# A change to a kernel

A Trainium2 kernel in raw Bass. Each change is traced through the code before it is run; then its result is given, and at the end why.

## The inputs

From the reference program:

~~~python
kernel_name = 'mk_adj_preln_d2_adj_64_a04720'
_drawn_inputs = setup_inputs
def setup_inputs(seed: int = 0):
    np.random.seed(seed)
    _w = jnp.asarray
    def _rec_inputs():
        import jax
        import jax.numpy as jnp
        _gk = jax.random.key(seed)
        x = -0.000929 + 1 * jax.random.normal(jax.random.fold_in(_gk, 1), (8192, 64), jnp.float32)
        _a = jax.random.bernoulli(jax.random.fold_in(_gk, 2), 0.00195312, (8192, 8192))
        _a = jnp.logical_or(_a, jnp.eye(8192, dtype=bool))
        _af = _a.astype(jnp.float32)
        _af = _af * jax.random.uniform(jax.random.fold_in(_gk, 3), (8192, 8192), jnp.float32, 0.05, 1)
        adj = _af
        return x, adj
    x, adj = _rec_inputs()
    def _L0_gnn_setup():
        import jax, jax.numpy as jnp
        import numpy as np
        N = 16384
        F = 64
        O = 64
        key = jax.random.key(seed)
        k1, k2, k3 = jax.random.split(key, 3)
        features = jax.random.normal(k1, (N, F), dtype=jnp.float32)
        adj = jax.random.uniform(k2, (N, N), dtype=jnp.float32)
        W = jax.random.normal(k3, (O, 2 * F), dtype=jnp.float32)
        return {'features': features, 'adj': adj, 'W': W}
    _L0_gnn_all = _L0_gnn_setup()
    _L0_gnn_in = {k: v for k, v in _L0_gnn_all.items() if k in ('W', )}
    del _L0_gnn_all
    def _L1_gnn_setup():
        import jax, jax.numpy as jnp
        import numpy as np
        N, D_IN, D_OUT = (8192, 64, 64)
        MAX_NEIGH = 100
        DECAY = 0.5
        key = jax.random.key(seed)
        k1, k2, k3, k4 = jax.random.split(key, 4)
        stdv = 1.0 / np.sqrt(D_OUT)
        inputs = {'input': jax.random.normal(k1, (N, D_IN), dtype=jnp.float32), 'adj': jax.random.randint(k2, (N, N), 0, 2).astype(jnp.float32), 'weight': jax.random.uniform(k3, (D_IN, D_OUT), minval=-stdv, maxval=stdv, dtype=jnp.float32), 'bias': jax.random.uniform(k4, (D_OUT,), minval=-stdv, maxval=stdv, dtype=jnp.float32)}
        return inputs
    _L1_gnn_all = _L1_gnn_setup()
    _L1_gnn_in = {k: v for k, v in _L1_gnn_all.items() if k in ('weight', 'bias', )}
    del _L1_gnn_all
    return {
        "x": x,
        "adj": adj,
        "L0_gnn_W": _L0_gnn_in["W"],
        "L1_gnn_weight": _L1_gnn_in["weight"],
        "L1_gnn_bias": _L1_gnn_in["bias"],
    }
def setup_inputs(seed=0):
    import zlib
    import numpy as np
    out = dict(_drawn_inputs(seed))
    spreads = {}
    factors = {'L1_gnn_bias': 4.366}
    for name, (base, spread) in spreads.items():
        noise = np.random.default_rng([zlib.crc32(name.encode()), seed]).standard_normal(out[name].shape)
        drawn = base * np.exp(spread * noise) if base else spread * noise
        out[name] = jnp.asarray(drawn.astype(out[name].dtype))
    for name, factor in factors.items():
        out[name] = (out[name] * factor).astype(out[name].dtype)
    return out
~~~

## The kernel

This version passes the check below. Parts that the changes do not touch are left out, as marked.

~~~python
from contextlib import ExitStack
import concourse.bass as bass
from concourse import mybir
ALU = mybir.AluOpType
ACT = mybir.ActivationFunctionType
AX_X = mybir.AxisListType.X
RMAX = bass.bass_isa.ReduceOp.max
F32 = mybir.dt.float32
BF16 = mybir.dt.bfloat16
F16 = mybir.dt.float16
U8 = mybir.dt.uint8
I16 = mybir.dt.int16
P = 128
F = 64
CHUNK = 512
STRIP = 2 * CHUNK
TILES = STRIP // P
GROUP = 4
SLOTS = 4
MAX_NEIGH = 100
EPS = 1e-5
SUPPORT_SCALE = 512.0
LO_SCALE = 2048.0
CODE_UNIT = 128.0
UNSCALE = 2.0 ** (127 - MAX_NEIGH) / SUPPORT_SCALE
PE_SUMS = 1
DVE_SHARE = 2560
def build_program(nc, x_t, adj_t, w_t, weight, bias, out_t):
    strips, groups = adj_t.shape[0], adj_t.shape[1]
    tiles = groups * GROUP
    blocks = groups // SLOTS
    assert groups % SLOTS == 0 and blocks >= 2 and strips >= 2 and tiles == strips * TILES
    ends = [tiles * e // 64 for e in (64, 56, 48, 32, 16, 0)]
    pieces = [(ends[q + 1], ends[q]) for q in range(5)]
    def direct_blocks(s):
        return min(blocks - 1, s * TILES // (GROUP * SLOTS))
    runs = []
    for s in range(strips):
        if s > 1 and direct_blocks(s) == runs[-1][2]:
            runs[-1][1] = s + 1
        else:
            runs.append([s, s + 1, direct_blocks(s), sum(blocks - direct_blocks(q) for q in range(s)),
                         sum(direct_blocks(q) for q in range(s))])
    stored_total = sum(blocks - direct_blocks(s) for s in range(strips))
    direct_total = sum(direct_blocks(s) for s in range(strips))
    BLOCK_TILES = GROUP * SLOTS
    def loop(engine, first, end, body):
        if end - first == 1:
            body(first)
        elif end > first:
            with engine.Fori(first, end) as i:
                body(i)
    codes = nc.dram_tensor("codes", (strips * groups, P, GROUP * STRIP), U8, kind="Internal").ap()
    adj_groups = adj_t.rearrange("s g p c -> (s g) p c")
    with ExitStack() as ctx:
        def sb(name, shape, dt):
            return ctx.enter_context(nc.sbuf_tensor(name, shape, dt))
        def psum(name):
            return ctx.enter_context(nc.psum_tensor(name, [P, CHUNK], F32))
        def sem(name):
            return ctx.enter_context(nc.semaphore(name))
# ... lines 62 to 72 left out
        neigh_t = sb("neigh_t", [P, CHUNK], F32)
# ... lines 74 to 76 left out
        t_a = sb("t_a", [P, TILES, F], F32)
        t_b = sb("t_b", [P, TILES, F], F32)
        t_c = sb("t_c", [P, TILES, F], F32)
# ... lines 80 to 93 left out
        rank_ps = [psum("rank_a"), psum("rank_b")]
        l0_ps = psum("l0")
        tr_ps = psum("tr")
        agg_ps = psum("agg")
        sup_ps = psum("sup")
        part_ps = ctx.enter_context(nc.psum_tensor("part", [P, STRIP], F32))
        lin_ps = tr_ps[:]
        deg_ps = sup_ps[:, 0:TILES]
        x_in = [sem(f"x_in{q}") for q in range(len(pieces))]
        par_in = sem("par_in")
        adj_in = [sem(f"adj_in{g}") for g in range(SLOTS)]
        hs_in = sem("hs_in")
        code_out = [sem(f"code_out{g}") for g in range(SLOTS)]
        code_in = [sem(f"code_in{g}") for g in range(SLOTS)]
        out_done = sem("out_done")
        sp_waits = sem("sp_waits")
        pool_chain = sem("pool_chain")
        consts = sem("consts")
        wmax_part = sem("wmax_part")
        wmax_all = sem("wmax_all")
        h_ready = sem("h_ready")
# ... lines 115 to 136 left out
        part_ready = sem("part_ready")
# ... lines 138 to 141 left out
        dve_step = sem("dve_step")
        dec_dve = sem("dec_dve")
        dec_act = sem("dec_act")
        l1_done = sem("l1_done")
        o_act = sem("o_act")
        o_dve = sem("o_dve")
        fin_ps = sem("fin_ps")
        y_ready = sem("y_ready")
        feat_o = [neigh_t, deg_part[:, 0:CHUNK]]
        def mask_at(g, k):
            return mask[:, g % 2, k, :]
        block = ctx.enter_context(nc.Block())
        @block.sync
        def _(sp):
            def wait(semaphore, count):
                sp.wait_ge(semaphore, count)
                sp.sem_inc(sp_waits, 1)
# ... lines 159 to 169 left out
            def load_block(s, b):
                for g in range(SLOTS):
                    n = s * groups + b * SLOTS + g
                    wait(mask_ready, n - SLOTS + 1)
                    if not isinstance(n, int) or n >= SLOTS + PE_SUMS:
                        wait(deg_added, n - SLOTS + 1 - PE_SUMS)
                    wait(l0_done, n - SLOTS + 1)
                    sp.dma_start(adj[:, g, :], adj_groups[n]).then_inc(adj_in[g], 16)
            load_block(0, 1)
            sp.wait_ge(h_ready, len(pieces))
            sp.dma_start(h_strip[:], h_all[:, 0:TILES, :]).then_inc(hs_in, 16)
            loop(sp, 2, blocks, lambda b: load_block(0, b))
            with sp.Fori(1, strips) as s:
                load_block(s, 0)
                wait(ht_ps, s)
                sp.dma_start(h_strip[:], h_all[:, bass.ds(s * TILES, TILES), :]).then_inc(hs_in, 16)
                loop(sp, 1, blocks, lambda b: load_block(s, b))
            total = strips * groups
            def load_codes(s, b, stored, before, prefetch):
                for g in range(SLOTS):
                    m = (before + b) * SLOTS + g
                    if prefetch:
                        last = total - SLOTS + g + 1
                        sp.wait_ge(mask_ready, last)
                        sp.wait_ge(deg_added, last - PE_SUMS)
                        sp.wait_ge(l0_done, last)
                    else:
                        wait(dec_dve, m - SLOTS + 1)
                        if not isinstance(m, int) or m >= 2 * SLOTS:
                            wait(dec_act, m + 1 - 2 * SLOTS)
                    sp.dma_start(adj[:, g, 0:STRIP].bitcast(U8), codes[s * groups + (stored * SLOTS - 1 - g) - b * SLOTS]
                                 ).then_inc(code_in[g], 16)
            def store_out(s):
                wait(y_ready, s + 1)
                sp.dma_start(out_t[:, bass.ds(s * TILES, TILES), :], t_a[:]).then_inc(out_done, 16)
            for q in range(SLOTS):
                sp.wait_ge(code_out[q], 16 * blocks)
            load_codes(0, 0, blocks, 0, True)
            load_codes(0, 1, blocks, 0, False)
            loop(sp, 2, blocks, lambda b: load_codes(0, b, blocks, 0, False))
            for q in range(SLOTS):
                sp.wait_ge(code_out[q], 16 * stored_total)
            for s0, s1, direct, stored0, _ in runs[1:]:
                stored = blocks - direct
                def codes_of(s):
                    before = (s - s0) * stored + stored0
                    load_codes(s, 0, stored, before, False)
                    loop(sp, 1, stored, lambda b: load_codes(s, b, stored, before, False))
                    store_out(s - 1)
                loop(sp, s0, s1, codes_of)
            store_out(strips - 1)
            sp.wait_ge(out_done, 16 * strips)
        @block.gpsimd
        def _(pool):
            steps = [0]
            def link(ins):
                steps[0] += 1
                ins.then_inc(pool_chain, 1)
                pool.wait_ge(pool_chain, steps[0])
            def diagonal(t, value, base):
                link(nc.gpsimd.affine_select(out=t, in_=t, compare_op=ALU.not_equal, fill=value, base=base,
                                             pattern=[[-1, t.shape[1]]], channel_multiplier=1))
            link(nc.gpsimd.memset(here[:], -1.0))
            link(nc.gpsimd.affine_select(out=here[:], in_=here[:], compare_op=ALU.is_gt, fill=0.0, base=0,
                                         pattern=[[-1, P]], channel_multiplier=1))
            diagonal(here[:], float(MAX_NEIGH), 0)
            link(nc.gpsimd.memset(carry[:], -1.0))
            link(nc.gpsimd.affine_select(out=carry[:], in_=carry[:], compare_op=ALU.is_gt, fill=0.0, base=0,
                                         pattern=[[1, P]], channel_multiplier=-1))
            diagonal(carry[:], -1.0 - MAX_NEIGH, 0)
            for matrix in (zeros, w1, w2, wn, ident, half_ones):
                link(nc.gpsimd.memset(matrix[:], 0.0))
            diagonal(ident[:], 1.0, 0)
            link(nc.gpsimd.memset(ones[:], 1.0))
            for half in range(2):
                link(nc.gpsimd.memset(half_ones[half * F:half * F + F, half:half + 1], 1.0))
            link(nc.gpsimd.memset(merge[:], 0.0))
            diagonal(merge[:], UNSCALE, 0)
            diagonal(merge[:], UNSCALE / LO_SCALE, -F)
            nc.gpsimd.nop().then_inc(consts, 1)
            pool.wait_ge(wmax_part, 1)
            nc.gpsimd.partition_all_reduce(wm[:, 3:4], wm[:, 2:3], P, RMAX).then_inc(wmax_all, 1)
        @block.tensor
        def _(pe):
            def rank(s, b, g, k, first, start):
                n = s * groups + b * SLOTS + g
                step = 2 * (GROUP * n + k)
                if k == 0:
                    pe.wait_ge(mask_ready, n + 1)
                for c in range(2):
                    cols = slice(c * CHUNK, (c + 1) * CHUNK)
                    if not (first and start):
                        pe.wait_ge(relu_done, step + c - 1)
                    if not start:
                        prev = mask_at(g, k - 1) if k else mask_at(g + 1, GROUP - 1)
                        nc.tensor.matmul(rank_ps[c][:], carry[:], prev[:, cols], start=False, stop=True,
                                         skip_group_check=True)
                    nc.tensor.matmul(rank_ps[c][:], here[:], mask_at(g, k)[:, cols], start=start, stop=True,
                                     skip_group_check=True).then_inc(rank_done, 1)
            def l0(s, b, g, k, first, start, opening_sums):
                n = s * groups + b * SLOTS + g
                if k == 0:
                    pe.wait_ge(adj_in[g], 16 * (s * blocks + b + 1))
                    pe.wait_ge(h_moved, n + 1)
                if start and not first:
# ... lines 275 to 286 left out
            def half_of(t):
                return slice(F * (t // 4), F * (t // 4) + F)
            def in_half(t):
                return slice((t % 4) * P, (t % 4 + 1) * P)
            def end_products(s):
                pe.wait_ge(hs_in, 16 * s)
                for t in range(TILES):
                    ins = nc.tensor.matmul(tr_ps[half_of(t), in_half(t)], h_strip[:, t, :], ident[:], start=True, stop=True)
                ins.then_inc(ht_ps, 1)
                pe.wait_ge(neigh_ready, s)
                for t in range(TILES):
                    ins = nc.tensor.matmul(agg_ps[:, t * F:(t + 1) * F], neigh_t[:, in_half(t)],
                                           w2[:, t // 4, :], start=True, stop=True)
                ins.then_inc(agg_done, 1)
# ... lines 301 to 317 left out
            def end_h1t(s):
                pe.wait_ge(h1_ready, s)
                for t in range(TILES):
                    ins = nc.tensor.matmul(tr_ps[half_of(t), in_half(t)], t_c[:, t, :], ident[:], start=True, stop=True)
                ins.then_inc(h1t_ps, 1)
            def end_support(s):
                pe.wait_ge(h1t_ready, s)
                for t in range(TILES):
                    ins = nc.tensor.matmul(sup_ps[:, t * F:(t + 1) * F], feat_t[:, in_half(t)], wn[:, t // 4, :],
                                           start=True, stop=True)
                ins.then_inc(sup_done, 1)
            def end_partial(s):
                pe.wait_ge(part_ready, s)
                for t in range(TILES):
                    ins = nc.tensor.matmul(tr_ps[:, t * F:(t + 1) * F], partial_t[:, t * P:(t + 1) * P], merge[:],
                                           start=True, stop=True)
                ins.then_inc(part_done, 1)
            end_at = {(0, 0): [end_products], (0, 2): [end_linear], (2, 1): [end_h1t], (2, 3): [end_support, end_partial]}
            def open_sums(s):
                if not isinstance(s, int) or s > 0:
                    pe.wait_ge(part_ready, s)
                for c in range(2):
                    nc.tensor.matmul(part_ps[:, c * CHUNK:(c + 1) * CHUNK], zeros[:, 0:P], zeros[:],
                                     start=True, stop=True, skip_group_check=True).then_inc(part_used, 1)
            def l1_direct(s, b, g, k):
                step = 2 * (GROUP * (s * groups + b * SLOTS + g) + k)
                parts = support_of(b * -BLOCK_TILES + (tiles - 1 - g * GROUP - k))
                for c in range(2):
                    cols = slice(c * CHUNK, (c + 1) * CHUNK)
                    pe.wait_ge(relu_done, step + c + 1)
                    ins = nc.tensor.matmul(part_ps[:, cols], parts, w_direct[:, k % 2, cols],
                                           start=False, stop=True, skip_group_check=True)
                ins.then_inc(part_used, 1)
            def support_of(tile):
                return support[:, bass.ds(tile, 1), :].rearrange("p a f -> p (a f)")
            def sweep_block(s, b, first, start, direct=False):
                for g in range(SLOTS):
                    for k in range(GROUP):
                        opening = start and g == 0 and k == 0
                        rank(s, b, g, k, first, opening)
                        l0(s, b, g, k, first, opening, first and start)
                        if direct:
                            l1_direct(s, b, g, k)
                        if start and not first:
                            for part in end_at.get((g, k), []):
                                part(s)
            pe.wait_ge(consts, 1)
            for s0, s1, direct, _, _ in runs:
                def strip(s):
                    first = s0 == 0
                    sweep_block(s, 0, first, True)
                    loop(pe, 1, blocks - direct, lambda b: sweep_block(s, b, first, False))
                    if direct:
                        pe.wait_ge(lo_done, s)
                    open_sums(s)
                    loop(pe, blocks - direct, blocks, lambda b: sweep_block(s, b, False, False, True))
                loop(pe, s0, s1, strip)
                if s0 == 0:
                    pe.wait_ge(par_in, 16 * 7)
            o_ps = rank_ps
            end_late = {0: [end_linear], 6: [end_h1t], 8: [end_support, end_partial]}
            def product_group(s, b, g, stored, before, start):
                m = (before + b) * SLOTS + g
                pe.wait_ge(dec_dve, m + 1)
                if not isinstance(m, int) or m >= SLOTS:
                    pe.wait_ge(dec_act, m + 1 - SLOTS)
                w = adj[:, g, 2 * STRIP:4 * STRIP].bitcast(BF16)
                for k in reversed(range(GROUP)):
                    tile = b * BLOCK_TILES + (tiles - stored * BLOCK_TILES + g * GROUP + (GROUP - 1 - k))
                    for c in range(2):
                        ins = nc.tensor.matmul(o_ps[c][:], support_of(tile),
                                               w[:, k * STRIP + c * CHUNK:k * STRIP + (c + 1) * CHUNK],
                                               start=start and g == 0 and k == GROUP - 1, stop=True,
                                               skip_group_check=True)
                ins.then_inc(l1_done, 1)
            def product_block(s, b, stored, before, start):
                if start:
                    pe.wait_ge(o_act, s)
                    pe.wait_ge(o_dve, s)
                for g in range(SLOTS):
                    product_group(s, b, g, stored, before, start)
                    if start and g == 1:
                        merge_parts(s)
            def merge_parts(s):
                for t in range(TILES):
                    ins = nc.tensor.matmul(agg_ps[:, t * F:(t + 1) * F], feat_o[t // 4][:, (t % 4) * P:(t % 4 + 1) * P],
                                           merge[:], start=True, stop=True)
                ins.then_inc(fin_ps, 1)
            pe.wait_ge(relu_done, 2 * tiles * strips)
            pe.wait_ge(lo_done, strips - 1)
            end_products(strips)
            for m in range(groups):
                if m == groups - TILES // GROUP:
                    pe.wait_ge(lo_done, strips)
                product_group(0, m // SLOTS, m % SLOTS, blocks, 0, m == 0)
                for part in end_late.get(m, []):
                    part(strips)
            for s0, s1, direct, stored0, _ in runs[1:]:
                stored = blocks - direct
                def product_strip(s):
                    before = (s - s0) * stored + stored0
                    product_block(s, 0, stored, before, True)
                    loop(pe, 1, stored, lambda b: product_block(s, b, stored, before, False))
                loop(pe, s0, s1, product_strip)
            pe.wait_ge(o_act, strips)
            pe.wait_ge(o_dve, strips)
            merge_parts(strips)
        @block.scalar
        def _(act):
            def relu(s, b, g, k):
                n = s * groups + b * SLOTS + g
                step = 2 * (GROUP * n + k)
                for c in range(2):
                    act.wait_ge(rank_done, step + c + 1)
                    nc.scalar.activation(code[:, g, k, c * CHUNK:(c + 1) * CHUNK], rank_ps[c][:], ACT.Relu
                                         ).then_inc(relu_done, 1)
            def relu_direct(s, b, g, k, direct, before):
                step = 2 * (GROUP * (s * groups + b * SLOTS + g) + k)
                nth = (b - (blocks - direct)) * BLOCK_TILES + (g * GROUP + k)
                act.wait_ge(part_used, (s + 1) * 2 + before * BLOCK_TILES + nth - 1)
                for c in range(2):
                    act.wait_ge(rank_done, step + c + 1)
                    nc.scalar.activation(w_direct[:, k % 2, c * CHUNK:(c + 1) * CHUNK].bitcast(I16), rank_ps[c][:],
                                         ACT.Relu, scale=CODE_UNIT).then_inc(relu_done, 1)
            def store_codes(s, b, g):
                n = s * groups + b * SLOTS + g
                act.wait_ge(relu_done, 2 * GROUP * (n + 1))
                act.dma_start(codes[n], code[:, g].rearrange("p k i -> p (k i)")).then_inc(code_out[g], 16)
            def partial_copy(s, before):
                act.wait_ge(part_used, s * 2 + before * BLOCK_TILES)
                nc.scalar.activation(partial_t[:], part_ps[:], ACT.Copy).then_inc(part_ready, 1)
            def move_h(s, b, g, first, start):
                n = s * groups + b * SLOTS + g
                if first:
                    tile = tiles - GROUP * (n + 1) if isinstance(n, int) and n < 3 * SLOTS else 0
                    act.wait_ge(h_ready, min(q + 1 for q in range(len(pieces)) if pieces[q][0] <= tile))
                if not (first and start and g < SLOTS):
                    act.wait_ge(l0_done, n - SLOTS + 1)
                wrapped = (tiles - GROUP * g) - b * BLOCK_TILES
                nc.scalar.activation(h_slot[:, g % SLOTS], h_wrap[:, bass.ds(wrapped, GROUP), :], ACT.Copy
                                     ).then_inc(h_moved, 1)
            def neigh_copy(s):
                act.wait_ge(l0_done, s * groups)
                nc.scalar.activation(neigh_t[:], l0_ps[:], ACT.Copy).then_inc(neigh_ready, 1)
            def ht_copy(s):
                act.wait_ge(ht_ps, s)
                nc.scalar.activation(feat_t[:], tr_ps[:], ACT.Relu).then_inc(ht_ready, 1)
            def h1t_copy(s):
                act.wait_ge(h1t_ps, s)
                nc.scalar.activation(feat_t[:], tr_ps[:], ACT.Relu).then_inc(h1t_ready, 1)
            def parts_of(s, part):
                return support[:, bass.ds((s - 1) * TILES, TILES), part * F:(part + 1) * F]
            def std(norm, count):
                act.wait_ge(var_ready, norm)
                nc.scalar.activation(st[:, 4, 0:count], st[:, 3, 0:count], ACT.Sqrt).then_inc(std_ready, 1)
            def x1_std(s):
                std(s + len(pieces), TILES)
            def support_hi(s):
                act.wait_ge(sup_done, s)
                nc.scalar.activation(parts_of(s, 0), sup_ps[:].rearrange("p (t f) -> p t f", f=F), ACT.Copy
                                     ).then_inc(hi_done, 1)
            def support_lo(s):
                act.wait_ge(res_ready, s)
                nc.scalar.activation(parts_of(s, 1), t_b[:], ACT.Copy, scale=LO_SCALE).then_inc(lo_done, 1)
            end_at = {(0, 1): ht_copy, (1, 2): x1_std, (2, 2): h1t_copy, (3, 0): support_hi, (3, 2): support_lo}
            def sweep_block(s, b, first, start, before, stored_before):
                if start and not first:
                    neigh_copy(s)
                for g in range(SLOTS):
                    if not (first and start):
                        act.wait_ge(code_out[g], (stored_before + b) * 16)
                    for k in range(GROUP):
                        relu(s, b, g, k)
                        if k == 2:
                            move_h(s, b, g + 1, first, start)
                        if first and isinstance(b, int) and (b * SLOTS + g, k) in x_std_at:
                            piece_std(x_std_at[b * SLOTS + g, k])
                        if first and start and g * GROUP + k == PE_SUMS * GROUP:
                            act.wait_ge(pe_sums_done, 1)
                            nc.scalar.activation(pe_sums, agg_ps[:], ACT.Copy, scale=1.0 / F).then_inc(pe_sums_ready, 1)
                        if start and not first:
                            if (g, k) == (1, 1):
                                partial_copy(s, before)
                            if (g, k) in end_at:
                                end_at[g, k](s)
                    store_codes(s, b, g)
            def direct_block(s, b, direct, before):
                for g in range(SLOTS):
                    for k in range(GROUP):
                        relu_direct(s, b, g, k, direct, before)
                        if k == 2:
                            move_h(s, b, g + 1, False, False)
            def piece_std(q):
                std(q + 1, pieces[q][1] - pieces[q][0])
# ... lines 512 to 515 left out
                def strip(s):
                    first = s0 == 0
                    before = (s - s0) * direct + direct0
                    stored_before = (s - s0) * (blocks - direct) + stored0
                    sweep_block(s, 0, first, True, before, stored_before)
                    if first:
                        sweep_block(s, 1, True, False, before, stored_before)
                    loop(act, 2 if first else 1, blocks - direct,
                         lambda b: sweep_block(s, b, first, False, before, stored_before))
                    loop(act, blocks - direct, blocks, lambda b: direct_block(s, b, direct, before))
                loop(act, s0, s1, strip)
            neigh_copy(strips)
            partial_copy(strips, direct_total)
            end_late = {4: x1_std, 9: h1t_copy, 11: support_hi, 13: support_lo}
            def sums_out(s, done):
                act.wait_ge(l1_done, done)
                nc.scalar.activation(feat_o[0][:], rank_ps[0][:], ACT.Copy).then_inc(o_act, 1)
            def decode(b, g, before):
                m = (before + b) * SLOTS + g
                act.wait_ge(code_in[g], (before + b + 1) * 16)
                act.wait_ge(l1_done, m - SLOTS + 1)
                cols = slice(DVE_SHARE, GROUP * STRIP)
                nc.scalar.activation(adj[:, g, 2 * STRIP:4 * STRIP].bitcast(I16)[:, cols],
                                     adj[:, g, 0:STRIP].bitcast(U8)[:, cols], ACT.Copy, scale=CODE_UNIT
                                     ).then_inc(dec_act, 1)
            ht_copy(strips)
            for m in range(SLOTS, groups):
                decode(m // SLOTS, m % SLOTS, 0)
                if m in end_late:
                    end_late[m](strips)
            for s0, s1, direct, stored0, _ in runs[1:]:
                stored = blocks - direct
                def decode_strip(s):
                    before = (s - s0) * stored + stored0
                    for g in range(SLOTS):
                        decode(0, g, before)
                        if g == 2:
                            sums_out(s, before * SLOTS)
                    loop(act, 1, stored, lambda b: [decode(b, g, before) for g in range(SLOTS)])
                loop(act, s0, s1, decode_strip)
            sums_out(strips, stored_total * SLOTS)
            for q in range(SLOTS):
                act.wait_ge(code_out[q], 16 * stored_total)
        @block.vector
        def _(dve):
            def per_tile(col, count=TILES):
                return st[:, col, 0:count].unsqueeze(2).to_broadcast([P, count, F])
            LN_STEPS = 9
            def statistics(src, centred, squares, count, done):
                nc.vector.tensor_reduce(st[:, 0, 0:count], src, AX_X, ALU.add).then_inc(dve_step, 1)
                dve.wait_ge(dve_step, done + 1)
                nc.vector.tensor_scalar(st[:, 1, 0:count], st[:, 0, 0:count], 1.0 / F, None, ALU.mult).then_inc(dve_step, 1)
                dve.wait_ge(dve_step, done + 2)
                nc.vector.tensor_tensor(centred, src, per_tile(1, count), ALU.subtract).then_inc(dve_step, 1)
                dve.wait_ge(dve_step, done + 3)
                nc.vector.tensor_tensor(squares, centred, centred, ALU.mult).then_inc(dve_step, 1)
                dve.wait_ge(dve_step, done + 4)
                nc.vector.tensor_reduce(st[:, 2, 0:count], squares, AX_X, ALU.add).then_inc(dve_step, 1)
                dve.wait_ge(dve_step, done + 5)
                nc.vector.tensor_scalar(st[:, 3, 0:count], st[:, 2, 0:count], 1.0 / F, EPS, ALU.mult, ALU.add
                                        ).then_inc(var_ready, 1)
            def root(count, done, norm):
                dve.wait_ge(std_ready, norm)
                nc.vector.reciprocal(st[:, 5, 0:count], st[:, 4, 0:count]).then_inc(dve_step, 1)
                dve.wait_ge(dve_step, done + 6)
                nc.vector.scalar_tensor_tensor(st[:, 6, 0:count], st[:, 3, 0:count], -0.5, st[:, 5, 0:count],
                                               ALU.mult, ALU.mult).then_inc(dve_step, 1)
                dve.wait_ge(dve_step, done + 7)
                nc.vector.tensor_tensor(st[:, 7, 0:count], st[:, 6, 0:count], st[:, 5, 0:count], ALU.mult
                                        ).then_inc(dve_step, 1)
                dve.wait_ge(dve_step, done + 8)
                nc.vector.scalar_tensor_tensor(st[:, 8, 0:count], st[:, 7, 0:count], 1.5, st[:, 5, 0:count],
                                               ALU.add, ALU.mult).then_inc(dve_step, 1)
                dve.wait_ge(dve_step, done + 9)
            def piece_of(q):
                t0, t1 = pieces[q]
                room = support[:].rearrange("p t f -> p (t f)").bitcast(F32)
                tmp = [room[:, r * (t1 - t0) * F:(r + 1) * (t1 - t0) * F].rearrange("p (t f) -> p t f", f=F)
                       for r in range(2)]
                return slice(t0, t1), t1 - t0, tmp, q * LN_STEPS + (1 if q > 0 else 0)
            def piece_statistics(q):
                part, count, tmp, done = piece_of(q)
                dve.wait_ge(x_in[q], 16)
                statistics(x_all[:, part, :], tmp[0], tmp[1], count, done)
            def piece_h(q):
                part, count, tmp, done = piece_of(q)
                root(count, done, q + 1)
                nc.vector.scalar_tensor_tensor(h_all[:, part, :], tmp[0], 0.0, per_tile(8, count), ALU.max, ALU.mult
                                               ).then_inc(h_ready, 1)
                if q == 0:
                    dve.wait_ge(h_ready, 1)
                    nc.vector.tensor_copy(h_wrap[:, 0:GROUP, :], h_all[:, tiles - GROUP:, :]).then_inc(dve_step, 1)
# ... lines 608 to 623 left out
            END_STEPS = 6 + LN_STEPS + 1
            def masks(s, b, g, first, start):
                n = s * groups + b * SLOTS + g
                dve.wait_ge(adj_in[g], 16 * (s * blocks + b + 1))
                if not (first and start and g < 2):
                    dve.wait_ge(rank_done, 2 * GROUP * (n - 1) + 2)
                nc.vector.tensor_scalar(mask[:, g % 2].rearrange("p k i -> p (k i)"), adj[:, g, :], 0.0, None,
                                        ALU.not_equal).then_inc(mask_ready, 1)
            def row_sums(s, b, g, first, start):
                n = s * groups + b * SLOTS + g
                if start and g == (PE_SUMS if first else 0):
                    if not first:
                        dve.wait_ge(deg_ready, s)
                    nc.vector.tensor_copy(deg_acc[:], adj[:, g, :]).then_inc(deg_added, 1)
                else:
                    dve.wait_ge(deg_added, n - PE_SUMS)
                    nc.vector.tensor_tensor(deg_acc[:], deg_acc[:], adj[:, g, :], ALU.add).then_inc(deg_added, 1)
            def base(s):
                return setup_done + (s - 1) * END_STEPS
            def fold(s):
                dve.wait_ge(deg_added, s * groups - PE_SUMS)
                half = GROUP * STRIP // 2
                nc.vector.tensor_tensor(deg_acc[:, 0:half], deg_acc[:, 0:half], deg_acc[:, half:], ALU.add
                                        ).then_inc(dve_step, 1)
                dve.wait_ge(dve_step, base(s) + 1)
                nc.vector.tensor_tensor(deg_part[:], deg_acc[:, 0:STRIP], deg_acc[:, STRIP:half], ALU.add
                                        ).then_inc(deg_ready, 1)
            def x1_part(s):
                own = x_all[:, bass.ds((s - 1) * TILES, TILES), :]
                at = base(s)
                dve.wait_ge(lin_done, s)
                nc.vector.tensor_scalar(st[:, 9, 0:TILES], deg_ps[:, 0:TILES], 1.0, None, ALU.add).then_inc(dve_step, 1)
                dve.wait_ge(dve_step, at + 2)
                nc.vector.reciprocal(st[:, 10, 0:TILES], st[:, 9, 0:TILES]).then_inc(dve_step, 1)
                dve.wait_ge(dve_step, at + 3)
                nc.vector.tensor_tensor(t_a[:], agg_ps[:].rearrange("p (t f) -> p t f", f=F), per_tile(10), ALU.mult
                                        ).then_inc(dve_step, 1)
                dve.wait_ge(dve_step, at + 4)
                nc.vector.tensor_tensor(t_b[:], t_a[:], lin_ps.rearrange("p (t f) -> p t f", f=F), ALU.add
                                        ).then_inc(dve_step, 1)
                dve.wait_ge(dve_step, at + 5)
                nc.vector.tensor_tensor(t_a[:], t_b[:], own, ALU.add).then_inc(dve_step, 1)
                dve.wait_ge(dve_step, at + 6)
                statistics(t_a[:], t_b[:], t_c[:], TILES, at + 6)
            def h1_part(s):
                own = x_all[:, bass.ds((s - 1) * TILES, TILES), :]
                root(TILES, base(s) + 6, s + len(pieces))
                nc.vector.tensor_tensor(t_c[:], t_b[:], per_tile(8), ALU.mult).then_inc(h1_ready, 1)
                nc.vector.tensor_tensor(own, t_a[:], bias_bc[:].unsqueeze(1).to_broadcast([P, TILES, F]), ALU.add
                                        ).then_inc(dve_step, 1)
            def residue(s):
                dve.wait_ge(hi_done, s)
                nc.vector.tensor_tensor(t_b[:], sup_ps[:].rearrange("p (t f) -> p t f", f=F),
                                        support[:, bass.ds((s - 1) * TILES, TILES), 0:F], ALU.subtract
                                        ).then_inc(res_ready, 1)
                dve.wait_ge(part_done, s)
                dve.wait_ge(dve_step, base(s) + END_STEPS)
                own = x_all[:, bass.ds((s - 1) * TILES, TILES), :]
                nc.vector.tensor_tensor(own, own, tr_ps[:].rearrange("p (t f) -> p t f", f=F), ALU.add
                                        ).then_inc(own_done, 1)
            def sweep_block(s, b, first, start):
                end = start and not first
                for g in range(SLOTS):
                    if end and g == 2:
                        x1_part(s)
                    masks(s, b, g, first, start)
                    if end and g == 0:
                        fold(s)
                    if end and g == 2:
                        h1_part(s)
                    row_sums(s, b, g, first, start)
                    if end and g == 3:
                        residue(s)
# ... lines 697 to 721 left out
            loop(dve, 2, blocks, lambda b: sweep_block(0, b, True, False))
            scale_weight(len(pieces) * LN_STEPS + 1)
            with dve.Fori(1, strips) as s:
                sweep_block(s, 0, False, True)
                loop(dve, 1, blocks, lambda b: sweep_block(s, b, False, False))
            fold(strips)
            end_late = {3: lambda s: (x1_part(s), h1_part(s)), 12: residue}
            def sums_out(s, done):
                dve.wait_ge(l1_done, done)
                nc.vector.tensor_copy(feat_o[1], rank_ps[1][:]).then_inc(o_dve, 1)
            def result(s):
                dve.wait_ge(fin_ps, s)
                if not isinstance(s, int) or s > 1:
                    dve.wait_ge(out_done, (s - 1) * 16)
                nc.vector.tensor_tensor(t_a[:], agg_ps[:].rearrange("p (t f) -> p t f", f=F),
                                        x_all[:, bass.ds((s - 1) * TILES, TILES), :], ALU.add).then_inc(y_ready, 1)
            def decode(b, g, before, empty):
                m = (before + b) * SLOTS + g
                dve.wait_ge(code_in[g], (before + b + 1) * 16)
                if not empty:
                    dve.wait_ge(l1_done, m - SLOTS + 1)
                cols = slice(0, GROUP * STRIP if empty else DVE_SHARE)
                nc.vector.tensor_scalar(adj[:, g, 2 * STRIP:4 * STRIP].bitcast(I16)[:, cols],
                                        adj[:, g, 0:STRIP].bitcast(U8)[:, cols], CODE_UNIT, None, ALU.mult
                                        ).then_inc(dec_dve, 1)
            for m in range(groups):
                decode(m // SLOTS, m % SLOTS, 0, m < SLOTS)
                if m in end_late:
                    end_late[m](strips)
            dve.wait_ge(own_done, strips)
            for s0, s1, direct, stored0, _ in runs[1:]:
                stored = blocks - direct
                def decode_strip(s):
                    before = (s - s0) * stored + stored0
                    for g in range(SLOTS):
                        decode(0, g, before, False)
                        if g == 2:
                            sums_out(s, before * SLOTS)
                    result(s)
                    loop(dve, 1, stored, lambda b: [decode(b, g, before, False) for g in range(SLOTS)])
                loop(dve, s0, s1, decode_strip)
            sums_out(strips, stored_total * SLOTS)
            result(strips)
def kernel(x, adj, L0_gnn_W, L1_gnn_weight, L1_gnn_bias):
    import numpy as np
    import concourse.bacc as bacc
    from concourse.bass_utils import run_bass_kernel_spmd
    x, adj = np.asarray(x), np.asarray(adj)
    n = x.shape[0]
    strips, tiles = n // STRIP, n // P
    adj_t = adj.reshape(strips, STRIP, tiles // GROUP, GROUP, P)[:, :, ::-1, ::-1, :]
    arrays = {
        "x_t": np.ascontiguousarray(x.reshape(tiles, P, F).transpose(1, 0, 2)),
        "adj_t": np.ascontiguousarray(adj_t.transpose(0, 2, 4, 3, 1)).reshape(strips, tiles // GROUP, P, GROUP * STRIP),
        "w_t": np.ascontiguousarray(np.asarray(L0_gnn_W).T),
        "weight": np.ascontiguousarray(L1_gnn_weight),
        "bias": np.ascontiguousarray(L1_gnn_bias),
    }
    nc = bacc.Bacc("TRN2", target_bir_lowering=False, num_devices=1)
    args = [nc.dram_tensor(k, a.shape, mybir.dt.from_np(a.dtype), kind="ExternalInput").ap() for k, a in arrays.items()]
    args.append(nc.dram_tensor("out_t", (P, tiles, F), F32, kind="ExternalOutput").ap())
    build_program(nc, *args)
    result = run_bass_kernel_spmd(nc, [arrays], core_ids=[0])
    return np.ascontiguousarray(result.results[0]["out_t"].transpose(1, 0, 2)).reshape(n, F)
~~~

## The check

Each version is built for the chip and then run in the instruction-level simulator with its race detector on. The run must end, and the outputs must be finite and agree with the reference within bounds. A version can fail by a data race, a semaphore race, a deadlock, NaN or inf, wrong values, a read of memory that it has not written, or a refusal by the build. The simulator fills memory that was never written with NaN and refuses most reads of bytes that still belong to an earlier tile.

## Change 1, to the kernel above

~~~diff
--- before.py
+++ after.py
@@ -17,6 +17,8 @@
 TILES = STRIP // P
 GROUP = 4
 SLOTS = 4
+SUMS_AT = 2
+MERGE_AT = 3
 MAX_NEIGH = 100
 EPS = 1e-5
 SUPPORT_SCALE = 512.0
@@ -41,6 +43,8 @@
         else:
             runs.append([s, s + 1, direct_blocks(s), sum(blocks - direct_blocks(q) for q in range(s)),
                          sum(direct_blocks(q) for q in range(s))])
+    stored_in = [blocks - direct_blocks(s) for s in range(strips)]
+    stored_before = [sum(stored_in[:s]) for s in range(strips)]
     stored_total = sum(blocks - direct_blocks(s) for s in range(strips))
     direct_total = sum(direct_blocks(s) for s in range(strips))
     BLOCK_TILES = GROUP * SLOTS
@@ -105,7 +109,7 @@
         hs_in = sem("hs_in")
         code_out = [sem(f"code_out{g}") for g in range(SLOTS)]
         code_in = [sem(f"code_in{g}") for g in range(SLOTS)]
-        out_done = sem("out_done")
+        out_done = [sem(f"out_done{half}") for half in range(2)]
         sp_waits = sem("sp_waits")
         pool_chain = sem("pool_chain")
         consts = sem("consts")
@@ -199,9 +203,6 @@
                             wait(dec_act, m + 1 - 2 * SLOTS)
                     sp.dma_start(adj[:, g, 0:STRIP].bitcast(U8), codes[s * groups + (stored * SLOTS - 1 - g) - b * SLOTS]
                                  ).then_inc(code_in[g], 16)
-            def store_out(s):
-                wait(y_ready, s + 1)
-                sp.dma_start(out_t[:, bass.ds(s * TILES, TILES), :], t_a[:]).then_inc(out_done, 16)
             for q in range(SLOTS):
                 sp.wait_ge(code_out[q], 16 * blocks)
             load_codes(0, 0, blocks, 0, True)
@@ -215,10 +216,7 @@
                     before = (s - s0) * stored + stored0
                     load_codes(s, 0, stored, before, False)
                     loop(sp, 1, stored, lambda b: load_codes(s, b, stored, before, False))
-                    store_out(s - 1)
                 loop(sp, s0, s1, codes_of)
-            store_out(strips - 1)
-            sp.wait_ge(out_done, 16 * strips)
         @block.gpsimd
         def _(pool):
             steps = [0]
@@ -249,6 +247,12 @@
             nc.gpsimd.nop().then_inc(consts, 1)
             pool.wait_ge(wmax_part, 1)
             nc.gpsimd.partition_all_reduce(wm[:, 3:4], wm[:, 2:3], P, RMAX).then_inc(wmax_all, 1)
+            for s in range(strips):
+                pool.wait_ge(y_ready, s + 1)
+                pool.dma_start(out_t[:, s * TILES:(s + 1) * TILES, :], t_a[:] if s % 2 == 0 else t_c[:]
+                               ).then_inc(out_done[s % 2], 16)
+            for half in range(2):
+                pool.wait_ge(out_done[half], 16 * strips // 2)
         @block.tensor
         def _(pe):
             def rank(s, b, g, k, first, start):
@@ -374,10 +378,10 @@
                 loop(pe, s0, s1, strip)
                 if s0 == 0:
                     pe.wait_ge(par_in, 16 * 7)
-            o_ps = rank_ps
-            end_late = {0: [end_linear], 6: [end_h1t], 8: [end_support, end_partial]}
+            o_ps = [[rank_ps[0][:], rank_ps[1][:]], [part_ps[:, 0:CHUNK], part_ps[:, CHUNK:STRIP]]]
+            end_late = {0: [end_linear], 7: [end_h1t], 9: [end_support, end_partial]}
             def product_group(s, b, g, stored, before, start):
-                m = (before + b) * SLOTS + g
+                m = b * SLOTS + (before * SLOTS + g)
                 pe.wait_ge(dec_dve, m + 1)
                 if not isinstance(m, int) or m >= SLOTS:
                     pe.wait_ge(dec_act, m + 1 - SLOTS)
@@ -385,20 +389,24 @@
                 for k in reversed(range(GROUP)):
                     tile = b * BLOCK_TILES + (tiles - stored * BLOCK_TILES + g * GROUP + (GROUP - 1 - k))
                     for c in range(2):
-                        ins = nc.tensor.matmul(o_ps[c][:], support_of(tile),
+                        ins = nc.tensor.matmul(o_ps[s % 2][c], support_of(tile),
                                                w[:, k * STRIP + c * CHUNK:k * STRIP + (c + 1) * CHUNK],
                                                start=start and g == 0 and k == GROUP - 1, stop=True,
                                                skip_group_check=True)
                 ins.then_inc(l1_done, 1)
             def product_block(s, b, stored, before, start):
-                if start:
-                    pe.wait_ge(o_act, s)
-                    pe.wait_ge(o_dve, s)
+                if start and s == 1:
+                    pe.wait_ge(part_ready, strips)
+                elif start:
+                    pe.wait_ge(o_act, s - 1)
+                    pe.wait_ge(o_dve, s - 1)
                 for g in range(SLOTS):
                     product_group(s, b, g, stored, before, start)
-                    if start and g == 1:
+                    if start and g == MERGE_AT:
                         merge_parts(s)
             def merge_parts(s):
+                pe.wait_ge(o_act, s)
+                pe.wait_ge(o_dve, s)
                 for t in range(TILES):
                     ins = nc.tensor.matmul(agg_ps[:, t * F:(t + 1) * F], feat_o[t // 4][:, (t % 4) * P:(t % 4 + 1) * P],
                                            merge[:], start=True, stop=True)
@@ -412,15 +420,9 @@
                 product_group(0, m // SLOTS, m % SLOTS, blocks, 0, m == 0)
                 for part in end_late.get(m, []):
                     part(strips)
-            for s0, s1, direct, stored0, _ in runs[1:]:
-                stored = blocks - direct
-                def product_strip(s):
-                    before = (s - s0) * stored + stored0
-                    product_block(s, 0, stored, before, True)
-                    loop(pe, 1, stored, lambda b: product_block(s, b, stored, before, False))
-                loop(pe, s0, s1, product_strip)
-            pe.wait_ge(o_act, strips)
-            pe.wait_ge(o_dve, strips)
+            for s in range(1, strips):
+                product_block(s, 0, stored_in[s], stored_before[s], True)
+                loop(pe, 1, stored_in[s], lambda b: product_block(s, b, stored_in[s], stored_before[s], False))
             merge_parts(strips)
         @block.scalar
         def _(act):
@@ -526,10 +528,11 @@
                 loop(act, s0, s1, strip)
             neigh_copy(strips)
             partial_copy(strips, direct_total)
-            end_late = {4: x1_std, 9: h1t_copy, 11: support_hi, 13: support_lo}
+            end_late = {6: x1_std, 9: h1t_copy, 11: support_hi, 13: support_lo}
             def sums_out(s, done):
                 act.wait_ge(l1_done, done)
-                nc.scalar.activation(feat_o[0][:], rank_ps[0][:], ACT.Copy).then_inc(o_act, 1)
+                nc.scalar.activation(feat_o[0][:], rank_ps[0][:] if s % 2 else part_ps[:, 0:CHUNK], ACT.Copy
+                                     ).then_inc(o_act, 1)
             def decode(b, g, before):
                 m = (before + b) * SLOTS + g
                 act.wait_ge(code_in[g], (before + b + 1) * 16)
@@ -543,16 +546,13 @@
                 decode(m // SLOTS, m % SLOTS, 0)
                 if m in end_late:
                     end_late[m](strips)
-            for s0, s1, direct, stored0, _ in runs[1:]:
-                stored = blocks - direct
-                def decode_strip(s):
-                    before = (s - s0) * stored + stored0
-                    for g in range(SLOTS):
-                        decode(0, g, before)
-                        if g == 2:
-                            sums_out(s, before * SLOTS)
-                    loop(act, 1, stored, lambda b: [decode(b, g, before) for g in range(SLOTS)])
-                loop(act, s0, s1, decode_strip)
+            for s in range(1, strips):
+                before = stored_before[s]
+                for g in range(SLOTS):
+                    decode(0, g, before)
+                    if g == SUMS_AT:
+                        sums_out(s, before * SLOTS)
+                loop(act, 1, stored_in[s], lambda b: [decode(b, g, before) for g in range(SLOTS)])
             sums_out(strips, stored_total * SLOTS)
             for q in range(SLOTS):
                 act.wait_ge(code_out[q], 16 * stored_total)
@@ -648,7 +648,7 @@
                 dve.wait_ge(dve_step, base(s) + 1)
                 nc.vector.tensor_tensor(deg_part[:], deg_acc[:, 0:STRIP], deg_acc[:, STRIP:half], ALU.add
                                         ).then_inc(deg_ready, 1)
-            def x1_part(s):
+            def x1_sum(s):
                 own = x_all[:, bass.ds((s - 1) * TILES, TILES), :]
                 at = base(s)
                 dve.wait_ge(lin_done, s)
@@ -663,8 +663,9 @@
                                         ).then_inc(dve_step, 1)
                 dve.wait_ge(dve_step, at + 5)
                 nc.vector.tensor_tensor(t_a[:], t_b[:], own, ALU.add).then_inc(dve_step, 1)
-                dve.wait_ge(dve_step, at + 6)
-                statistics(t_a[:], t_b[:], t_c[:], TILES, at + 6)
+            def x1_statistics(s):
+                dve.wait_ge(dve_step, base(s) + 6)
+                statistics(t_a[:], t_b[:], t_c[:], TILES, base(s) + 6)
             def h1_part(s):
                 own = x_all[:, bass.ds((s - 1) * TILES, TILES), :]
                 root(TILES, base(s) + 6, s + len(pieces))
@@ -685,7 +686,8 @@
                 end = start and not first
                 for g in range(SLOTS):
                     if end and g == 2:
-                        x1_part(s)
+                        x1_sum(s)
+                        x1_statistics(s)
                     masks(s, b, g, first, start)
                     if end and g == 0:
                         fold(s)
@@ -725,15 +727,15 @@
                 sweep_block(s, 0, False, True)
                 loop(dve, 1, blocks, lambda b: sweep_block(s, b, False, False))
             fold(strips)
-            end_late = {3: lambda s: (x1_part(s), h1_part(s)), 12: residue}
+            end_late = {3: x1_sum, 5: x1_statistics, 7: h1_part, 12: residue}
             def sums_out(s, done):
                 dve.wait_ge(l1_done, done)
-                nc.vector.tensor_copy(feat_o[1], rank_ps[1][:]).then_inc(o_dve, 1)
+                nc.vector.tensor_copy(feat_o[1], rank_ps[1][:] if s % 2 else part_ps[:, CHUNK:STRIP]).then_inc(o_dve, 1)
             def result(s):
                 dve.wait_ge(fin_ps, s)
-                if not isinstance(s, int) or s > 1:
-                    dve.wait_ge(out_done, (s - 1) * 16)
-                nc.vector.tensor_tensor(t_a[:], agg_ps[:].rearrange("p (t f) -> p t f", f=F),
+                if s > 2:
+                    dve.wait_ge(out_done[(s - 1) % 2], (s - 1) // 2 * 16)
+                nc.vector.tensor_tensor(t_a[:] if s % 2 else t_c[:], agg_ps[:].rearrange("p (t f) -> p t f", f=F),
                                         x_all[:, bass.ds((s - 1) * TILES, TILES), :], ALU.add).then_inc(y_ready, 1)
             def decode(b, g, before, empty):
                 m = (before + b) * SLOTS + g
@@ -749,17 +751,21 @@
                 if m in end_late:
                     end_late[m](strips)
             dve.wait_ge(own_done, strips)
-            for s0, s1, direct, stored0, _ in runs[1:]:
-                stored = blocks - direct
-                def decode_strip(s):
-                    before = (s - s0) * stored + stored0
-                    for g in range(SLOTS):
-                        decode(0, g, before, False)
-                        if g == 2:
-                            sums_out(s, before * SLOTS)
+            for s in range(1, strips):
+                before = stored_before[s]
+                for g in range(SLOTS):
+                    decode(0, g, before, False)
+                    if g == SUMS_AT:
+                        sums_out(s, before * SLOTS)
+                if stored_in[s] > 1:
+                    decode(1, 0, before, False)
+                    decode(1, 1, before, False)
                     result(s)
-                    loop(dve, 1, stored, lambda b: [decode(b, g, before, False) for g in range(SLOTS)])
-                loop(dve, s0, s1, decode_strip)
+                    decode(1, 2, before, False)
+                    decode(1, 3, before, False)
+                    loop(dve, 2, stored_in[s], lambda b: [decode(b, g, before, False) for g in range(SLOTS)])
+                else:
+                    result(s)
             sums_out(strips, stored_total * SLOTS)
             result(strips)
 def kernel(x, adj, L0_gnn_W, L1_gnn_weight, L1_gnn_bias):
~~~

### Trace

1. The hunks, in diff order.
   - Constants SUMS_AT=2 and MERGE_AT=3 are added, with lists `stored_in` and `stored_before`.
   - `out_done` becomes two semaphores.
   - `store_out` and its final wait leave the sync queue. The gpsimd queue gets eight output DMAs from `t_a` or `t_c`.
   - On tensor, `o_ps` alternates between `rank_ps` and the two banks of `part_ps`. `end_h1t` moves from m=6 to 7, and `end_support`/`end_partial` from 8 to 9.
   - `product_block` waits for `part_ready` or for `o_act`/`o_dve` at s-1. `merge_parts` moves from g==1 to g==3, with its own waits. The strips are unrolled.
   - On scalar, `x1_std` moves from 4 to 6, `sums_out` picks its bank by parity, and the strips are unrolled.
   - On vector, `x1_part` is split into `x1_sum` and `x1_statistics` at m=3 and 5, with `h1_part` at 7. `sums_out` and `result` go by parity, and `result` moves after `decode(1, 1)`, or after block 0 when one block is stored.

2. Numbers. n=8192 gives strips=8, groups=16, tiles=64, blocks=4. `direct_blocks(s) = min(3, s*8//16)` gives 0,0,1,1,2,2,3,3. So `stored_in` = 4,4,3,3,2,2,1,1 and `stored_before` = 0,4,8,11,14,16,18,19, total 20. The old formula `(s - s0) * stored + stored0` gives the same numbers (s=3: 3+8=11; s=7: 1+18=19), so the sync queue's codes agree with the consumers.

3. Does each reader take the right bank? Strip 0's product goes to `o_ps[0]`, which is `rank_ps`, and `sums_out(1)` reads `rank_ps` because s is odd. Strip 1 goes to `part_ps`, and `sums_out(2)` reads `part_ps`. Strip 7 goes to `part_ps`, and `sums_out(8)` reads `part_ps`. The values match.

4. Is `part_ps` free at strip 1? Its last reader is `partial_copy(strips, ...)`, the eighth increment of `part_ready`. `pe.wait_ge(part_ready, strips)` closes this. For s=2 the wait is o_act and o_dve at 1, which are `sums_out(1)`'s reads of `rank_ps`. For s=7 it is 6, which is `sums_out(6)` reading strip 5's product in `part_ps`. Scalar and vector read different banks of `part_ps` while tensor writes the `rank_ps` pair, so no bank is shared at one time.

5. Can the late end work of strip 8 deadlock?
   - Vector: `x1_sum` after m=3, `x1_statistics` after 5, `h1_part` after 7, where it needs `std_ready`.
   - Scalar gives that after decode m=6, which needs `l1_done` 3.
   - Tensor m=7 needs `dec_dve` 8 and `dec_act` 4 (m=4..7), then waits `h1_ready`, which vector gives without any later product.
   - Scalar's `h1t_copy` follows decode 9 (`l1_done` 6). Tensor's m=9 needs `dec_act` 6, and `end_support` then finds `h1t_ready`.
   - `support_hi` at 11, `residue` at 12 and `support_lo` at 13 all come before tensor's wait for `lo_done` at m=14.
   
   No cycle. The split keeps the `dve_step` counts: `base(s) + 6` is reached before the statistics.

6. `end_linear` is partly left out, but its place at m=0 is unchanged. The wait `lin_done` at s still precedes the reads in `x1_sum`.

7. Output buffers. `result(1)` writes `t_a`; gpsimd s=0 waits `y_ready` 1 and sends `t_a`. `result(2)` writes `t_c`, sent by s=1. `result(3)` waits `out_done[0]` >= 16, `result(4)` waits `out_done[1]` >= 16, and `result(8)` waits `out_done[1]` >= 48, i.e. three DMAs. Each half ends at 16*8//2=64. No two DMAs on one semaphore are in flight together, since the next on that half follows the `result` that waited. The DMAs are fp32 to fp32 SBUF to DRAM on gpsimd, and nothing forbids that. `t_c` was last read by `end_h1t(8)` at m=7, long before `result(2)`, by way of `l1_done` waits.

8. Is `agg_ps` free when `merge_parts(s)` writes it? `result(s-1)` reads it on vector before vector issues `sums_out(s)`. Scalar and vector queues are strict FIFO, and the `o_dve` >= s wait in `merge_parts` covers it.

9. Who protects `feat_o`? `merge_parts(s)` reads `feat_o[0]` (`neigh_t`) in its first four matmuls and `feat_o[1]` in the last four. `sums_out(s+1)` overwrites them after `act.wait_ge(l1_done, done)`, with done = 4*`stored_before[s+1]`. Does that count cover the merge?
   - s=1: the merge follows group m=19. `sums_out(2)` waits 32, raised by later groups m=20..31. Matmuls complete in program order, so it is covered.
   - s=5: stored 2, before 16. The merge follows m=67; `sums_out(6)` waits 72, raised by m=71. Covered.
   - s=6: stored 1, before 18. Groups m=72..75; the merge at g==3 comes after m=75. `sums_out(7, 76)` waits 76, and 76 is raised by `ins.then_inc(l1_done, 1)` of m=75, issued before `merge_parts(6)`. Not covered.

10. Does another wait on scalar order it? Before `sums_out(7)` scalar runs decodes m=76,77,78. Decode m=78 waits `l1_done` >= 75 and `code_in[2]` >= 320. That load waits `dec_dve` >= 75, the decode of m=74, and `dec_act` >= 71. Vector's `result(6)`, which waits `fin_ps` 6, comes after its decode of m=75, so none of these counts implies `fin_ps` 6. Scalar has no wait for `fin_ps`. The write of `neigh_t` by `sums_out(7)` is therefore unordered with `merge_parts(6)`'s reads.

11. The vector half: `result(6)` waits `fin_ps` >= 6 and precedes `sums_out(7)` on the same queue, so `feat_o[1]` is safe. The exposure is `feat_o[0]` alone.

12. It recurs at s=7: `merge_parts(7)` follows m=79, whose increment makes 80, and `sums_out(8, 80)` on scalar waits only for 80. Before the change, the merge at g==1 was followed by g=2 and g=3 of the same block, so even a one-block strip raised `l1_done` to its end after the merge. Moving it to g==3 removes that cover.

13. Forecast. The banks, output buffers and late schedule hold. The missing order on `neigh_t` between `merge_parts(6)` and scalar's `sums_out(7)` is independent of schedule: no chain of waits joins the two, and both are released by the same `l1_done` count of 76. A race detector should report it. Wrong values would come only if the overwrite really lands first, so a data race ranks first.

Verdict before the run: it fails with a data race (chance of passing: 4 in 100).

### Result

The version failed with a data race.

~~~text
RaceCondition: Single-core race (core 0)
WRITE(neigh_t) without proper synchronization with prior op READ(neigh_t) which is PE instruction #4569, but this WRITE is only synchronized with PE instructions through #4568.
Prior Instruction I-5866 :  PE Matmult wait:S[o_dve]>=6 out=[dt.float32@agg_set:[[512, 128], [1, 64]]] in=[dt.float32@merge_set:[[64, 128], [1, 64]], dt.float32@neigh_t_set:[[512, 128], [1, 128]]] start_tensor_calc=True stop_tensor_calc=True tile_size=(128, 128) tile_position=(0, 0) 
Current Instruction I-9534 : ACT Activation wait:S[l1_done]>=76 out=[dt.float32@neigh_t_set:[[512, 128], [1, 512]]] in=[dt.float32@rank_a_set:[[512, 128], [1, 512]], 0, 1, 0] func=ActivationFunctionType.Copy  update:S[o_act]++1
~~~

## Trying a fix

Steps 9 to 12 found it. `I-5866`, waiting for `o_dve` >= 6, is the first matmul of `merge_parts(6)`, reading `neigh_t`; `I-9534`, waiting for `l1_done` >= 76, is scalar's `sums_out(7)`. Scalar needs a `fin_ps` wait, which also covers `sums_out(8)` and keeps `MERGE_AT`.

~~~diff
--- before.py
+++ after.py
@@ -532,4 +532,6 @@
             def sums_out(s, done):
                 act.wait_ge(l1_done, done)
+                if s > 1:
+                    act.wait_ge(fin_ps, s - 1)
                 nc.scalar.activation(feat_o[0][:], rank_ps[0][:] if s % 2 else part_ps[:, 0:CHUNK], ACT.Copy
                                      ).then_inc(o_act, 1)
~~~

`fin_ps` reaches s-1 on the last matmul of `merge_parts(s - 1)`, so all reads of `feat_o[0]` precede the overwrite. That merge needs only `o_act` and `o_dve` at s-1, raised earlier, so no cycle forms. Its next increment needs `o_act` at s, so it is ordered after the new wait and cannot race it. Vector already has this order through `result`. The remaining risk is a second fault in the rescheduled end work or the gpsimd stores, hidden by the early stop. Chance of passing: 90 in 100.

The patched version passed the check.

The run confirms that the added order satisfies the check; the patched version was not run on a chip. The patch cures the fault: scalar's copy can no longer start beside a merge that reads `neigh_t`, an overlap given up. A merge placed earlier in one-block strips would do too, but gives up part of the change. "That merge needs only `o_act` and `o_dve`" is false: `merge_parts(6)` also follows m=75, which needs `dec_dve` 76 and `dec_act` 72.

## Why change 1 failed

The deciding rule is that a semaphore orders only work up to the instruction that raised it. The code shows it, and the Trainium skill says that engines meet only through semaphores. Before the change, groups 2 and 3 raised `l1_done` after the merge, in tensor's order. On a chip scalar could overwrite sums that the merge has not yet loaded into the array as its stationary operand, so wrong output is possible; not run.

The trace in hindsight. The forecast was right, and for the reported cause. Steps 9 and 10 decided it.

Step 13 is false in "both are released by the same `l1_done` count of 76": only the scalar write waits for that. `merge_parts(6)` follows m=75 in tensor's queue and waits for `o_act` and `o_dve` at 6.

Step 12's repeat, `merge_parts(7)` against `sums_out(8, 80)`, is not named by the message; the patched version orders it with `fin_ps` 7. Step 6 is inexact in calling `end_linear` partly left out: none of its body is printed, only its places in `end_at` and `end_late`, so the step rested on unseen code. The patched version's pass bears out steps 2 to 8 for the simulator only.

To carry over. When a reader is moved later within a counted loop, recount, at the shortest trip count, whether the count that frees its buffer is still raised after the reader; here the one-block strips lost the groups that had followed the merge.
